# A change to a kernel

A Trainium2 kernel in raw Bass. Each change is traced through the code before it is run; then its result is given, and at the end why.

## The inputs

From the reference program:

~~~python
kernel_name = 'mk_prb_d1_jaxref_r8_b42707'
_drawn_inputs = setup_inputs
def setup_inputs(seed: int=0):
    np.random.seed(seed)
    _w = jnp.asarray
    def _L0_attn_setup():
        import jax, jax.numpy as jnp
        import numpy as np
        B, T, D, R = (4, 256, 128, 32)
        key = jax.random.key(seed)
        kx, ku = jax.random.split(key)
        x = jax.random.normal(kx, (B, T, D), dtype=jnp.float32)
        U = jax.random.normal(ku, (D, R), dtype=jnp.float32) * 0.05
        return {'x': x, 'U': U}
    _L0_attn_in = _L0_attn_setup()
    def _L0_ffn_setup():
        import jax, jax.numpy as jnp
        import numpy as np
        B, S, H = (4, 256, 128)
        E, K = (8, 2)
        I_R, I_S = (4 * H, 8 * H)
        CAP_FACTOR = 1.25
        SCALE = 1.0
        key = jax.random.key(seed)
        ks = jax.random.split(key, 9)
        std = 0.02
        return {'x': jax.random.normal(ks[0], (B, S, H), jnp.float32), 'router_w': std * jax.random.normal(ks[1], (E, H), jnp.float32), 'rg': std * jax.random.normal(ks[2], (E, H, I_R), jnp.float32), 'ru': std * jax.random.normal(ks[3], (E, H, I_R), jnp.float32), 'rd': std * jax.random.normal(ks[4], (E, I_R, H), jnp.float32), 'sg': std * jax.random.normal(ks[5], (H, I_S), jnp.float32), 'su': std * jax.random.normal(ks[6], (H, I_S), jnp.float32), 'sd': std * jax.random.normal(ks[7], (I_S, H), jnp.float32)}
    _L0_ffn_in = _L0_ffn_setup()
    _d = {'L0_attn_x': _L0_attn_in['x'], 'L0_attn_U': _L0_attn_in['U'], 'L0_ffn_router_w': _L0_ffn_in['router_w'], 'L0_ffn_rg': _L0_ffn_in['rg'], 'L0_ffn_ru': _L0_ffn_in['ru'], 'L0_ffn_rd': _L0_ffn_in['rd'], 'L0_ffn_sg': _L0_ffn_in['sg'], 'L0_ffn_su': _L0_ffn_in['su'], 'L0_ffn_sd': _L0_ffn_in['sd']}
    _x0 = _d['L0_attn_x']
    _d['L0_attn_x'] = jax.random.normal(jax.random.fold_in(jax.random.key(seed), 1), (4, 512, 128), dtype=_x0.dtype)
    del _x0
    return _d
def setup_inputs(seed=0):
    import zlib
    import numpy as np
    out = dict(_drawn_inputs(seed))
    spreads = {}
    factors = {'L0_attn_U': 8.0,
     'L0_ffn_router_w': 8.0,
     'L0_ffn_rg': 8.0,
     'L0_ffn_ru': 8.0,
     'L0_ffn_rd': 8.0,
     'L0_ffn_sg': 6.802,
     'L0_ffn_su': 6.762,
     'L0_ffn_sd': 6.765}
    for name, (base, spread) in spreads.items():
        noise = np.random.default_rng([zlib.crc32(name.encode()), seed]).standard_normal(out[name].shape)
        drawn = base * np.exp(spread * noise) if base else spread * noise
        out[name] = jnp.asarray(drawn.astype(out[name].dtype))
    for name, factor in factors.items():
        out[name] = (out[name] * factor).astype(out[name].dtype)
    return out
~~~

## The kernel

This version passes the check below. Parts that the changes do not touch are left out, as marked.

~~~python
from contextlib import ExitStack
import concourse.bass as bass
from concourse import mybir
ALU = mybir.AluOpType
ACT = mybir.ActivationFunctionType
AX_X = mybir.AxisListType.X
F32 = mybir.dt.float32
F32R = mybir.dt.float32r
BF16 = mybir.dt.bfloat16
I32 = mybir.dt.int32
P = 128
LN_EPS = 1e-5
RMS_EPS = 1.1920928955078125e-07
CAP_FACTOR = 1.25
TOP_K = 2
def moe_attention_kernel(nc, x_in, U_in, rw_in, rg_in, ru_in, rd_in, sg_in, su_in, sd_in, out):
    B, S, D = x_in.shape
    R = U_in.shape[1]
    E, _, IR = rg_in.shape
    IS = sg_in.shape[1]
    assert D == P and S == 512 and R == 32 and TOP_K == 2
    T = B * S
    NT = T // P
    TG = S // P
    CAP = max(int(CAP_FACTOR * T / E), 1)
    CR = IR // P
    CS = IS // P
    ZROW = E * CAP
    TAIL = CAP - 2 * P
    assert 0 < TAIL <= P and E <= 8
    EARLY = 2
    ZCH = E * CAP // P
    def block_job(b):
        return b if b == 0 else b + E
    def block_chunk(b):
        return CS * b if b < EARLY else CS * b + CR * E
    def expert_job(e):
        return 1 + e
    def expert_chunk(e):
        return CS * EARLY + CR * e
    slots_dram = nc.dram_tensor("slots_dram", (E * CAP, D), F32).ap()
    eout_dram = nc.dram_tensor("eout_dram", (E * CAP + 1, D), F32).ap()
    x_v = x_in.rearrange("b (t p) d -> b p t d", p=P)
    out_v = out.rearrange("b (t p) d -> b p t d", p=P)
    def slot_rows(dram, e):
        lo = e * CAP
        return (dram[lo:lo + 2 * P, :].rearrange("(p r) d -> p r d", r=2),
                dram[lo + 2 * P:lo + CAP, :])
    with ExitStack() as ctx:
        def sb(name, shape, dt=F32):
            return ctx.enter_context(nc.sbuf_tensor(name, shape, dt))
        def sem(name):
            return ctx.enter_context(nc.semaphore(name))
        acc = sb("acc", [P, NT, D])
        xn = sb("xn", [P, NT, D + 1])
        xnT_hi = sb("xnT_hi", [P, T], F32R)
        xnT_lo = sb("xnT_lo", [P, T], F32R)
        ident = sb("ident", [P, P])
        zeros = sb("zeros", [P, D])
        minus_ones = sb("minus_ones", [P, P])
        tri = sb("tri", [P, P], BF16)
        ones_bf = sb("ones_bf", [P, P], BF16)
# ... lines 63 to 84 left out
        mv = sb("mv", [P, NT, 2])
# ... lines 86 to 90 left out
        rstd = sb("rstd", [P, 2, NT])
        nmr = sb("nmr", [P, NT])
# ... lines 93 to 103 left out
        i2 = sb("i2", [P, NT])
        e2 = sb("e2", [P, NT])
        e2p = sb("e2p", [P, NT])
        wgt = sb("wgt", [P, 2, NT])
        incl = sb("incl", [P, E, NT])
        pos = sb("pos", [P, E, NT])
        over = sb("over", [P, E, NT])
# ... lines 111 to 113 left out
        slot_i = sb("slot_i", [P, 2, NT], I32)
# ... lines 115 to 119 left out
        ew_hi = sb("ew_hi", [P, 2, 2, IR], F32R)
        ew_lo = sb("ew_lo", [P, 2, 2, IR], F32R)
        rd = sb("rd", [P, 3, CR, D])
        xg = sb("xg", [P, 2, 3, D])
        xgT_hi = sb("xgT_hi", [P, 2, CAP], F32R)
        xgT_lo = sb("xgT_lo", [P, 2, CAP], F32R)
        silu = sb("silu", [P, 2, S])
        hid_s = sb("hid_s", [P, 2, CS, S])
        assert CS == 2 * TG and B >= 2
        probs = hid_s[:, 1, :, :].rearrange("p (b j) i -> p b j i", b=2)
        hid_e = sb("hid_e", [P, 2, CR, CAP])
        eo = sb("eo", [P, 2, 3, D])
        got = sb("got", [P, NT, 2, D])
        bank = [ctx.enter_context(nc.psum_tensor(f"bank{i}", [P, 512], F32)) for i in range(8)]
        gate_b = [bank[0], bank[2]]
        up_b = [bank[1], bank[3]]
        down_b = [bank[4], bank[5]]
        turn_b = [bank[6], bank[7]]
# ... lines 138 to 149 left out
        xg_loaded = [sem(f"xg_loaded{i}") for i in range(2)]
        zero_filled = sem("zero_filled")
        scattered = sem("scattered")
        eo_written = [sem(f"eo_written{i}") for i in range(2)]
        eo_last_written = sem("eo_last_written")
        gathered = [sem(f"gathered{t}") for t in range(NT)]
        out_written = sem("out_written")
        pool_step = sem("pool_step")
        consts = sem("consts")
        zeros_set = sem("zeros_set")
        dve_const = sem("dve_const")
        dve_step = sem("dve_step")
        ve_ready = sem("ve_ready")
        root_ready = sem("root_ready")
        rstd_ready, nmr_ready = sem("rstd_ready"), sem("nmr_ready")
        xn_ready = sem("xn_ready")
        xn_ready_act = sem("xn_ready_act")
# ... lines 167 to 184 left out
        block_added, eo_ready = sem("block_added"), sem("eo_ready")
        summed = sem("summed")
        block = ctx.enter_context(nc.Block())
        @block.sync
        def _(sp):
            def load_expert_weights(e, s):
                sp.dma_start(ew_raw[:, s, 0, :], rg_in[e]).then_inc(ew_loaded[s], 16)
                sp.dma_start(ew_raw[:, s, 1, :], ru_in[e]).then_inc(ew_loaded[s], 16)
            def load_down(e, s):
                sp.dma_start(rd[:, s, :, :], rd_in[e].rearrange("(c p) d -> p c d", p=P)
                             ).then_inc(rd_loaded[s], 16)
            def load_slots(e, s):
                main, tail = slot_rows(slots_dram, e)
                sp.dma_start(xg[:, s, 0:2, :], main).then_inc(xg_loaded[s], 16)
                sp.dma_start(xg[0:TAIL, s, 2, :], tail).then_inc(xg_loaded[s], 16)
            sp.dma_start(acc[:, 0:TG, :], x_v[0]).then_inc(x_in_s[0], 16)
            sp.dma_start(rw_raw[:, :], rw_in).then_inc(rw_loaded, 16)
            sp.dma_start(U_raw[:, :], U_in).then_inc(U_loaded, 16)
            for g in range(1, B):
                sp.dma_start(acc[:, TG * g:TG * g + TG, :], x_v[g]).then_inc(x_in_s[g], 16)
            for h in range(2):
                cols = slice(IS // 2 * h, IS // 2 * (h + 1))
                sp.dma_start(sw_raw[:, 0, cols], sg_in[:, cols]).then_inc(sw_loaded[h], 16)
                sp.dma_start(sw_raw[:, 1, cols], su_in[:, cols]).then_inc(sw_loaded[h], 16)
            sp.wait_ge(zeros_set, 1)
            sp.dma_start(slots_dram.rearrange("(p a) d -> p a d", p=P),
                         zeros[:, :].rearrange("p (o d) -> p o d", o=1).to_broadcast([P, ZCH, D])
                         ).then_inc(zero_filled, 16)
            sp.dma_start(eout_dram[ZROW:ZROW + 1, :], zeros[0:1, 0:D]).then_inc(zero_filled, 16)
            sp.dma_start(sd[:, :, :], sd_in.rearrange("(c p) d -> p c d", p=P)).then_inc(sd_loaded, 16)
            for e in range(2):
                load_expert_weights(e, e)
                load_down(e, e)
            sp.wait_ge(scattered, 16 * 2 * NT)
            for e in range(2):
                load_slots(e, e)
            for e in range(E - 2):
                sp.wait_ge(ew_ready, e + 1)
                load_expert_weights(e + 2, e % 2)
                sp.wait_ge(xg_turned, e + 1)
                load_slots(e + 2, e % 2)
                if e >= 1:
                    sp.wait_ge(job_done, expert_job(e - 1) + 1)
                load_down(e + 2, (e + 2) % 3)
            sp.wait_ge(eo_ready, E)
            main, tail = slot_rows(eout_dram, E - 1)
            sp.dma_start(main, eo[:, (E - 1) % 2, 0:2, :]).then_inc(eo_last_written, 16)
            sp.dma_start(tail, eo[0:TAIL, (E - 1) % 2, 2, :]).then_inc(eo_last_written, 16)
            for g in range(B - 1):
                sp.wait_ge(summed, TG * (g + 1))
                sp.dma_start(out_v[g], acc[:, TG * g:TG * g + TG, :]).then_inc(out_written, 16)
            sp.wait_ge(block_added, B)
            sp.dma_start(out_v[B - 1], acc[:, TG * (B - 1):NT, :]).then_inc(out_written, 16)
            sp.wait_ge(out_written, 16 * B)
        @block.gpsimd
        def _(pool):
            steps = [0]
            def after(ins):
                steps[0] += 1
                ins.then_inc(pool_step, 1)
                pool.wait_ge(pool_step, steps[0])
            G = nc.gpsimd
            G.memset(minus_ones[:, :], -1.0)
            after(G.memset(ones_f[:, :], 1.0))
            G.affine_select(out=ident[:, :], in_=ones_f[:, :], compare_op=ALU.is_equal,
                            fill=0.0, base=0, pattern=[[-1, P]], channel_multiplier=1)
# ... lines 251 to 255 left out
            G.affine_select(out=seg[:, :].rearrange("p (e t) -> p e t", e=E),
                            in_=ones_f[:, 0:E * NT].rearrange("p (e t) -> p e t", e=E),
                            compare_op=ALU.is_gt, fill=0.0, base=0,
                            pattern=[[0, E], [1, NT]], channel_multiplier=0).then_inc(consts, 1)
            pool.wait_ge(consts, 1)
            after(G.memset(yL[3 * R:3 * R + 2, :].bitcast(F32), 1.0))
            pool.wait_ge(U_hi_s, 1)
            for j in range(3):
                last = G.tensor_tensor(U_lo[:, j, :], U_raw[:, :], U_hi[:, j, :].bitcast(F32), ALU.subtract)
            last.then_inc(U_ready, 1)
            for i in range(CS // 2):
                cols = slice(2 * P * i, 2 * P * (i + 1))
                pool.wait_ge(sw_hi_s, i + 1)
                G.tensor_tensor(sw_lo[:, :, cols], sw_raw[:, :, cols], sw_hi[:, :, cols].bitcast(F32),
                                ALU.subtract).then_inc(sw_ready, 1)
            pool.wait_ge(zero_filled, 32)
            pool.wait_ge(xn_ready, B)
            pool.wait_ge(xn_ready_act, B)
            pool.wait_ge(slots_ready, 1)
            for t in range(NT):
                for k in range(2):
                    G.indirect_dma_start(
                        slots_dram, bass.IndirectOffsetOnAxis(slot_i[:, k, t:t + 1], 0), xn[:, t, 0:D], None,
                        bounds_check=E * CAP - 1, oob_is_err=False).then_inc(scattered, 16)
            def split_weights(e):
                pool.wait_ge(ew_hi_s, 2 * (e + 1))
                G.tensor_tensor(ew_lo[:, e % 2, :, :], ew_raw[:, e % 2, :, :],
                                ew_hi[:, e % 2, :, :].bitcast(F32), ALU.subtract).then_inc(ew_ready, 1)
            split_weights(0)
            for e in range(E):
                if e + 1 < E:
                    split_weights(e + 1)
                if e >= 1:
                    main, tail = slot_rows(eout_dram, e - 1)
                    pool.wait_ge(eo_ready, e)
                    s = (e - 1) % 2
                    G.dma_start(main, eo[:, s, 0:2, :]).then_inc(eo_written[s], 16)
                    G.dma_start(tail, eo[0:TAIL, s, 2, :]).then_inc(eo_written[s], 16)
            for s in range(2):
                pool.wait_ge(eo_written[s], 32 * ((E - s) // 2))
            pool.wait_ge(eo_last_written, 32)
            for t in range(NT):
                for k in range(2):
                    G.indirect_dma_start(
                        got[:, t, k, :], None, eout_dram, bass.IndirectOffsetOnAxis(slot_i[:, k, t:t + 1], 0),
                        bounds_check=ZROW, oob_is_err=False).then_inc(gathered[t], 16)
        @block.scalar
        def _(act):
            C = nc.scalar
            def root_of(gs):
                ts = slice(TG * gs[0], TG * (gs[-1] + 1))
                act.wait_ge(ve_ready, gs[0] // 2 + 1)
                C.activation(root[:, :, ts], ve[:, :, ts], ACT.Sqrt, scale=0.25).then_inc(root_ready, 1)
            def normalize(g):
                act.wait_ge(nmr_ready, g // 2 + 1)
                for t in range(TG * g + TG // 2, TG * g + TG):
                    last = C.activation(xn[:, t, 0:D], acc[:, t, :], ACT.Identity, bias=nmr[:, t:t + 1],
                                        scale=rstd[:, 0, t:t + 1])
                last.then_inc(xn_ready_act, 1)
            def turned_hi(g):
                act.wait_ge(xnT_turned, g + 1)
                C.copy(xnT_hi[:, S * g:S * g + S], turn_b[g % 2][:, :]).then_inc(xnT_hi_s, 1)
            def y_hi(g):
                cols = slice(S * g, S * g + S)
# ... lines 320 to 340 left out
            def silu_chunk(q, n):
                act.wait_ge(chunk_done, q + 1)
                if q >= 2:
                    act.wait_ge(hid_ready, q - 1)
                C.activation(silu[:, q % 2, 0:n], gate_b[q % 2][:, 0:n], ACT.Silu).then_inc(silu_ready, 1)
            def round_weights(e, w):
                if w == 0:
                    act.wait_ge(ew_loaded[e % 2], 32 * (e // 2 + 1))
                    if e >= 2:
                        act.wait_ge(chunk_done, expert_chunk(e - 1))
                C.copy(ew_hi[:, e % 2, w, :], ew_raw[:, e % 2, w, :]).then_inc(ew_hi_s, 1)
            def slots_hi(e):
                act.wait_ge(xg_turned, e + 1)
                if e >= 2:
                    act.wait_ge(chunk_done, expert_chunk(e - 1))
                C.copy(xgT_hi[:, e % 2, :], turn_b[e % 2][:, 0:CAP]).then_inc(xg_hi_s, 1)
            def expert_out(e):
                act.wait_ge(job_done, expert_job(e) + 1)
                if e >= 2:
                    act.wait_ge(eo_written[e % 2], 32 * (e // 2))
                o = down_b[expert_job(e) % 2]
                C.copy(eo[:, e % 2, 0:2, :], o[:, 0:2 * D].rearrange("p (r d) -> p r d", r=2))
                C.copy(eo[0:TAIL, e % 2, 2, :], o[0:TAIL, 2 * D:3 * D]).then_inc(eo_ready, 1)
            act.wait_ge(U_loaded, 16)
            for j in range(3):
                last = C.copy(U_hi[:, j, :], U_raw[:, :])
            last.then_inc(U_hi_s, 1)
            act.wait_ge(rwT_turned, 1)
            C.copy(rwT[:, 0:E], rw_ps).then_inc(rwT_hi_s, 1)
            def round_shared(i):
# ... lines 371 to 408 left out
            round_weights(0, 0)
            round_weights(0, 1)
            exps(3)
            for c in range(CS):
                silu_chunk(block_chunk(1) + c, S)
            slots_hi(0)
            for e in range(E):
                if e + 1 < E:
# ... lines 417 to 420 left out
                        round_weights(e + 1, c)
                if e >= 1:
                    expert_out(e - 1)
            expert_out(E - 1)
            for b in range(EARLY, B):
                for c in range(CS):
                    silu_chunk(block_chunk(b) + c, S)
        @block.vector
        def _(dve):
            steps = [0]
            V = nc.vector
            def mark(ins):
                steps[0] += 1
                ins.then_inc(dve_step, 1)
            def settle():
                dve.wait_ge(dve_step, steps[0])
            def then(ins):
                mark(ins)
                settle()
            V.memset(zeros[:, :], 0.0).then_inc(zeros_set, 1)
            V.memset(half[:, :], -0.5)
            V.memset(ones_bf[:, :], 1.0)
            V.memset(xn[:, :, D:D + 1], 1.0)
            dve.wait_ge(consts, 1)
            V.tensor_copy(e_ids[:, :], e_ids_i[:, :])
            then(V.tensor_scalar(row97[:, :], part_i[:, :], float(3 * R + 1), -1.0, ALU.is_equal, ALU.mult))
# ... lines 447 to 462 left out
            def rstd_of(gs):
# ... lines 464 to 470 left out
                V.reciprocal(rstd[:, :, ts], nw_c[:, :, ts]).then_inc(rstd_ready, 1)
                dve.wait_ge(rstd_ready, n)
                V.scalar_tensor_tensor(out=nmr[:, ts], in0=mv[:, ts, 0], scalar=-1.0, in1=rstd[:, 0, ts],
                                       op0=ALU.mult, op1=ALU.mult).then_inc(nmr_ready, 1)
            def normalize(g):
                for t in range(TG * g, TG * g + TG // 2):
                    last = V.tensor_scalar(xn[:, t, 0:D], acc[:, t, :], mv[:, t, 0:1], rstd[:, 0, t:t + 1],
                                           ALU.subtract, ALU.mult)
                last.then_inc(xn_ready, 1)
            def turned_lo(g):
                cols = slice(S * g, S * g + S)
                dve.wait_ge(xnT_hi_s, g + 1)
                V.tensor_tensor(xnT_lo[:, cols], turn_b[g % 2][:, :], xnT_hi[:, cols].bitcast(F32),
                                ALU.subtract).then_inc(xnT_ready, 1)
# ... lines 485 to 504 left out
            def per_token(ap):
                return ap.rearrange("p (t o) -> p t o", o=1).to_broadcast([P, NT, E])
            ids = e_ids[:, :].rearrange("p (o e) -> p o e", o=1).to_broadcast([P, NT, E])
            def route_logits():
                dve.wait_ge(lg_copied, 1)
                then(V.tensor_tensor(z2[:, :, :], lg[:, :, 0:E], lg[:, :, E:2 * E], ALU.add))
                then(V.tensor_tensor(z[:, :, :], z2[:, :, :], per_token(rms[:, :]), ALU.mult))
                mark(V.tensor_reduce(m1[:, :], z[:, :, :], AX_X, ALU.max))
            def route_best():
                settle()
                then(V.tensor_tensor(z2[:, :, :], z[:, :, :], per_token(m1[:, :]), ALU.subtract))
                then(V.tensor_scalar(z[:, :, :], z2[:, :, :], -87.5, None, ALU.max))
                mark(V.tensor_scalar(z2[:, :, :], z[:, :, :], 0.0, float(E), ALU.is_lt, ALU.mult))
# ... lines 518 to 556 left out
            def route_weights():
                dve.wait_ge(e2_ready, 1)
                then(V.tensor_scalar(e2p[:, :], e2[:, :], 1.0, None, ALU.add))
                then(V.reciprocal(wgt[:, 0, :], e2p[:, :]))
                then(V.tensor_tensor(wgt[:, 1, :], wgt[:, 0, :], e2[:, :], ALU.mult))
            def y_lo(g):
                cols = slice(S * g, S * g + S)
                ps = turn_b[g % 2]
                dve.wait_ge(y_hi_s, g + 1)
                V.tensor_tensor(yR[R:2 * R, cols], ps[R:2 * R, :], yL[R:2 * R, cols].bitcast(F32),
                                ALU.subtract)
# ... lines 568 to 576 left out
            def add_attention(b, h):
                dve.wait_ge(att_done, 2 * b + h + 1)
                o = down_b[h][:, 0:2 * (D + 1)].rearrange("p (r c) -> p r c", r=2)
                t = TG * b + 2 * h
                then(V.reciprocal(rden[:, t:t + 2], o[:, :, D]))
                for r in range(2):
                    last = V.scalar_tensor_tensor(out=acc[:, t + r, :], in0=o[:, r, 0:D],
                                                  scalar=rden[:, t + r:t + r + 1], in1=acc[:, t + r, :],
                                                  op0=ALU.mult, op1=ALU.add)
                last.then_inc(att_added, 1)
            def mult_chunk(q, n, hid):
                dve.wait_ge(silu_ready, q + 1)
                V.tensor_tensor(hid, up_b[q % 2][:, 0:n], silu[:, q % 2, 0:n], ALU.mult).then_inc(hid_ready, 1)
            def slots_lo(e):
                dve.wait_ge(xg_hi_s, e + 1)
                V.tensor_tensor(xgT_lo[:, e % 2, :], turn_b[e % 2][:, 0:CAP],
                                xgT_hi[:, e % 2, :].bitcast(F32), ALU.subtract).then_inc(xg_ready, 1)
            def block_sum(b):
                dve.wait_ge(job_done, block_job(b) + 1)
                if b == B - 1:
                    dve.wait_ge(summed, NT)
                elif b > 0:
                    dve.wait_ge(att_added, 2 * (b + 1))
                a = acc[:, TG * b:TG * b + TG, :].rearrange("p t d -> p (t d)")
                V.tensor_tensor(a, down_b[block_job(b) % 2][:, :], a, ALU.add).then_inc(block_added, 1)
            def mult_of_block(b, c):
                if b >= 2 and c == 0:
                    dve.wait_ge(job_done, block_job(b - 2) + 1)
                mult_chunk(block_chunk(b) + c, S, hid_s[:, b % 2, c, :])
            def add_gathered(t):
                if t < 3 * TG:
                    dve.wait_ge(block_added, t // TG + 1)
                dve.wait_ge(gathered[t], 32)
                then(V.scalar_tensor_tensor(out=acc[:, t, :], in0=got[:, t, 0, :], scalar=wgt[:, 0, t:t + 1],
                                            in1=acc[:, t, :], op0=ALU.mult, op1=ALU.add))
                V.scalar_tensor_tensor(out=acc[:, t, :], in0=got[:, t, 1, :], scalar=wgt[:, 1, t:t + 1],
                                       in1=acc[:, t, :], op0=ALU.mult, op1=ALU.add).then_inc(summed, 1)
            route_logits()
            mult_of_block(0, 0)
            route_best()
# ... lines 617 to 641 left out
            for b in range(1, B):
                add_attention(b, 0)
                add_attention(b, 1)
            for c in range(CS):
                mult_of_block(1, c)
            slots_lo(0)
            for e in range(E):
                if e + 1 < E:
                    slots_lo(e + 1)
                if e >= 2:
                    dve.wait_ge(job_done, expert_job(e - 2) + 1)
                for c in range(CR):
                    mult_chunk(expert_chunk(e) + c, CAP, hid_e[:, e % 2, c, :])
            for c in range(CS):
                mult_of_block(2, c)
                if c == 0:
                    block_sum(1)
            for c in range(CS):
                mult_of_block(3, c)
                add_gathered(c)
            block_sum(2)
            for t in range(CS, 3 * TG):
                add_gathered(t)
            for t in range(3 * TG, NT):
                add_gathered(t)
            block_sum(3)
        @block.tensor
        def _(pe):
            M = nc.tensor.matmul
# ... lines 671 to 674 left out
            def turn(g):
                pe.wait_ge(xn_ready, g + 1)
                pe.wait_ge(xn_ready_act, g + 1)
                if g >= 2:
                    pe.wait_ge(xnT_ready, g - 1)
                for j in range(TG):
                    last = nc.tensor.transpose(turn_b[g % 2][:, P * j:P * j + P], xn[:, TG * g + j, 0:D],
                                               ident[:, :])
                last.then_inc(xnT_turned, 1)
            def logits(g):
                pe.wait_ge(xnT_ready, g + 1)
                for t in range(TG * g, TG * g + TG):
                    M(lg_ps[:, t, :], xnT_hi[:, P * t:P * t + P], rwT[:, :], start=True, stop=False)
                    last = M(lg_ps[:, t, :], xnT_lo[:, P * t:P * t + P], rwT[:, :], start=False, stop=True)
                last.then_inc(lg_done, 1)
# ... lines 690 to 698 left out
            def norms(g):
                pe.wait_ge(ysq_ready, g + 1)
                M(turn_b[g % 2][3 * R:3 * R + 2, :], half[:, :], ysq[:, S * g:S * g + S], start=True, stop=True
                  ).then_inc(n_done, 1)
# ... lines 703 to 723 left out
            def attend(b, h):
# ... lines 725 to 731 left out
                for i in range(2 * h, 2 * h + 2):
                    for j in range(TG):
                        last = M(down_b[h][:, (D + 1) * (i % 2):(D + 1) * (i % 2 + 1)],
                                 probs[:, b % 2, j, P * i:P * i + P], xn[:, TG * b + j, :],
                                 start=(j == 0), stop=(j == TG - 1))
                last.then_inc(att_done, 1)
            def ranks():
                pe.wait_ge(sel_ready, 1)
                s = sel[:, :, :].rearrange("p e t -> p (e t)")
                M(bank[5][:, rank_cols], tri[:, :], s, start=True, stop=False)
                M(bank[5][:, rank_cols], ones_f[0:1, :], slot0[0:1, :, :].rearrange("p e t -> p (e t)"),
                  start=False, stop=True)
                M(tot_ps, ones_bf[:, :], s, start=True, stop=True).then_inc(rank_done, 1)
# ... lines 745 to 751 left out
            def up_block(b, cs=range(CS)):
                for c in cs:
                    if b == 0:
                        pe.wait_ge(sw_ready, c // 2 + 1)
                    up_chunk(block_chunk(b) + c, S, lambda w: sw_hi[:, w, P * c:P * c + P],
                             lambda w: sw_lo[:, w, P * c:P * c + P],
                             xnT_hi[:, S * b:S * b + S], xnT_lo[:, S * b:S * b + S])
            def bank_free(job):
                if job == 0:
                    pe.wait_ge(rwT_ready, 1)
                elif job <= 2:
                    pe.wait_ge(att_added, 2 * B)
                elif job - 2 <= E:
                    pe.wait_ge(eo_ready, job - 2)
                else:
                    pe.wait_ge(block_added, job - 2 - E + 1)
            def down_block(b):
                job = block_job(b)
                bank_free(job)
                if b == 0:
                    pe.wait_ge(sd_loaded, 16)
                pe.wait_ge(hid_ready, block_chunk(b) + CS)
                for i in range(TG):
                    for c in range(CS):
                        last = M(down_b[job % 2][:, D * i:D * i + D], hid_s[:, b % 2, c, P * i:P * i + P],
                                 sd[:, c, :], start=(c == 0), stop=(c == CS - 1))
                last.then_inc(job_done, 1)
            def turn_slots(e):
                s = e % 2
                pe.wait_ge(xg_loaded[s], 32 * (e // 2 + 1))
                if e >= 2:
                    pe.wait_ge(xg_ready, e - 1)
                for r in range(3):
                    n = P if r < 2 else TAIL
                    last = nc.tensor.transpose(turn_b[s][:, P * r:P * r + n], xg[0:n, s, r, :],
                                               ident[0:n, 0:n])
                last.then_inc(xg_turned, 1)
            def up_expert(e):
                s = e % 2
                pe.wait_ge(ew_ready, e + 1)
                pe.wait_ge(xg_ready, e + 1)
                for c in range(CR):
                    up_chunk(expert_chunk(e) + c, CAP, lambda w: ew_hi[:, s, w, P * c:P * c + P],
                             lambda w: ew_lo[:, s, w, P * c:P * c + P], xgT_hi[:, s, :], xgT_lo[:, s, :])
            def down_expert(e):
                job = expert_job(e)
                bank_free(job)
                pe.wait_ge(rd_loaded[e % 3], 16 * (e // 3 + 1))
                pe.wait_ge(hid_ready, expert_chunk(e) + CR)
                for r in range(3):
                    n = P if r < 2 else TAIL
                    for c in range(CR):
                        last = M(down_b[job % 2][0:n, D * r:D * r + D], hid_e[:, e % 2, c, P * r:P * r + n],
                                 rd[:, e % 3, c, :], start=(c == 0), stop=(c == CR - 1))
                last.then_inc(job_done, 1)
# ... lines 807 to 841 left out
                if b == 0:
                    norms(3)
                attend(b, 1)
            up_block(1)
            turn_slots(0)
            for e in range(E):
                if e + 1 < E:
                    turn_slots(e + 1)
                up_expert(e)
                if e >= 1:
                    down_expert(e - 1)
            down_expert(E - 1)
            down_block(1)
            up_block(2)
            up_block(3)
            down_block(2)
            down_block(3)
_INS = ['L0_attn_x', 'L0_attn_U', 'L0_ffn_router_w', 'L0_ffn_rg', 'L0_ffn_ru', 'L0_ffn_rd',
        'L0_ffn_sg', 'L0_ffn_su', 'L0_ffn_sd']
_OUTS = [((4, 512, 128), 'float32')]
def kernel(**inputs):
# ... lines 863 to 868 left out
    for name in _INS:
        a = _np.ascontiguousarray(inputs[name])
        arrays[f"in_{name}_dram"] = a
        args.append(nc.dram_tensor(f"in_{name}_dram", a.shape, _mybir.dt.from_np(a.dtype), kind="ExternalInput").ap())
    for i, (shape, dtype) in enumerate(_OUTS):
        dt = _mybir.dt.from_np(_np.dtype(dtype))
        args.append(nc.dram_tensor(f"out_{i}_dram", shape, dt, kind="ExternalOutput").ap())
    moe_attention_kernel(nc, *args)
    r = _run(nc, [arrays], core_ids=[0])
    got = tuple(r.results[0][f"out_{i}_dram"] for i in range(len(_OUTS)))
    return got[0]
~~~

## The check

Each version is built for the chip and then run in the instruction-level simulator with its race detector on. The run must end, and the outputs must be finite and agree with the reference within bounds. A version can fail by a data race, a semaphore race, a deadlock, NaN or inf, wrong values, a read of memory that it has not written, or a refusal by the build. The simulator fills memory that was never written with NaN and refuses most reads of bytes that still belong to an earlier tile.

## Change 1, to the kernel above

~~~diff
--- before.py
+++ after.py
@@ -28,35 +28,36 @@
     ZROW = E * CAP
     TAIL = CAP - 2 * P
     assert 0 < TAIL <= P and E <= 8
-    EARLY = 2
-    ZCH = E * CAP // P
+    EARLY = B - 1
+    RW = D + 2
+    XB = 5
     def block_job(b):
-        return b if b == 0 else b + E
+        return b if b < EARLY else b + E
     def block_chunk(b):
         return CS * b if b < EARLY else CS * b + CR * E
     def expert_job(e):
-        return 1 + e
+        return EARLY + e
     def expert_chunk(e):
         return CS * EARLY + CR * e
-    slots_dram = nc.dram_tensor("slots_dram", (E * CAP, D), F32).ap()
-    eout_dram = nc.dram_tensor("eout_dram", (E * CAP + 1, D), F32).ap()
+    slots_dram = nc.dram_tensor("slots_dram", (E * CAP, RW), F32).ap()
+    routed_dram = nc.dram_tensor("routed_dram", (2 * T, D), F32).ap()
     x_v = x_in.rearrange("b (t p) d -> b p t d", p=P)
     out_v = out.rearrange("b (t p) d -> b p t d", p=P)
-    def slot_rows(dram, e):
-        lo = e * CAP
-        return (dram[lo:lo + 2 * P, :].rearrange("(p r) d -> p r d", r=2),
-                dram[lo + 2 * P:lo + CAP, :])
+    routed_v = routed_dram.rearrange("(k b t p) d -> k b p t d", k=2, b=B, p=P)
     with ExitStack() as ctx:
         def sb(name, shape, dt=F32):
             return ctx.enter_context(nc.sbuf_tensor(name, shape, dt))
         def sem(name):
             return ctx.enter_context(nc.semaphore(name))
         acc = sb("acc", [P, NT, D])
-        xn = sb("xn", [P, NT, D + 1])
+        row1 = sb("row1", [P, NT, RW + 1])
+        row2 = sb("row2", [P, NT, RW])
+        xn = row1[:, :, 2:RW]
+        xn_ones = row1[:, :, 2:RW + 1]
         xnT_hi = sb("xnT_hi", [P, T], F32R)
         xnT_lo = sb("xnT_lo", [P, T], F32R)
         ident = sb("ident", [P, P])
-        zeros = sb("zeros", [P, D])
+        fill = sb("fill", [P, RW])
         minus_ones = sb("minus_ones", [P, P])
         tri = sb("tri", [P, P], BF16)
         ones_bf = sb("ones_bf", [P, P], BF16)
@@ -104,7 +105,6 @@
         i2 = sb("i2", [P, NT])
         e2 = sb("e2", [P, NT])
         e2p = sb("e2p", [P, NT])
-        wgt = sb("wgt", [P, 2, NT])
         incl = sb("incl", [P, E, NT])
         pos = sb("pos", [P, E, NT])
         over = sb("over", [P, E, NT])
@@ -120,7 +120,7 @@
         ew_hi = sb("ew_hi", [P, 2, 2, IR], F32R)
         ew_lo = sb("ew_lo", [P, 2, 2, IR], F32R)
         rd = sb("rd", [P, 3, CR, D])
-        xg = sb("xg", [P, 2, 3, D])
+        xg = sb("xg", [P, XB, 3, RW])
         xgT_hi = sb("xgT_hi", [P, 2, CAP], F32R)
         xgT_lo = sb("xgT_lo", [P, 2, CAP], F32R)
         silu = sb("silu", [P, 2, S])
@@ -129,7 +129,7 @@
         probs = hid_s[:, 1, :, :].rearrange("p (b j) i -> p b j i", b=2)
         hid_e = sb("hid_e", [P, 2, CR, CAP])
         eo = sb("eo", [P, 2, 3, D])
-        got = sb("got", [P, NT, 2, D])
+        routed = [row1[:, :, 2:RW], row2[:, :, 2:RW]]
         bank = [ctx.enter_context(nc.psum_tensor(f"bank{i}", [P, 512], F32)) for i in range(8)]
         gate_b = [bank[0], bank[2]]
         up_b = [bank[1], bank[3]]
@@ -151,12 +151,15 @@
         zero_filled = sem("zero_filled")
         scattered = sem("scattered")
         eo_written = [sem(f"eo_written{i}") for i in range(2)]
-        eo_last_written = sem("eo_last_written")
-        gathered = [sem(f"gathered{t}") for t in range(NT)]
+        routed_loaded = [sem(f"routed_loaded{g}") for g in range(B)]
+        row2_copied = sem("row2_copied")
+        routed_zeroed = sem("routed_zeroed")
         out_written = sem("out_written")
         pool_step = sem("pool_step")
         consts = sem("consts")
-        zeros_set = sem("zeros_set")
+        fill_set, fill_zeroed = sem("fill_set"), sem("fill_zeroed")
+        numbered = sem("numbered")
+        wgt_ready = sem("wgt_ready")
         dve_const = sem("dve_const")
         dve_step = sem("dve_step")
         ve_ready = sem("ve_ready")
@@ -194,9 +197,10 @@
                 sp.dma_start(rd[:, s, :, :], rd_in[e].rearrange("(c p) d -> p c d", p=P)
                              ).then_inc(rd_loaded[s], 16)
             def load_slots(e, s):
-                main, tail = slot_rows(slots_dram, e)
-                sp.dma_start(xg[:, s, 0:2, :], main).then_inc(xg_loaded[s], 16)
-                sp.dma_start(xg[0:TAIL, s, 2, :], tail).then_inc(xg_loaded[s], 16)
+                rows = slots_dram[e * CAP:(e + 1) * CAP, :]
+                sp.dma_start(xg[:, e % XB, 0:2, :], rows[0:2 * P, :].rearrange("(p r) d -> p r d", r=2)
+                             ).then_inc(xg_loaded[s], 16)
+                sp.dma_start(xg[0:TAIL, e % XB, 2, :], rows[2 * P:CAP, :]).then_inc(xg_loaded[s], 16)
             sp.dma_start(acc[:, 0:TG, :], x_v[0]).then_inc(x_in_s[0], 16)
             sp.dma_start(rw_raw[:, :], rw_in).then_inc(rw_loaded, 16)
             sp.dma_start(U_raw[:, :], U_in).then_inc(U_loaded, 16)
@@ -206,15 +210,21 @@
                 cols = slice(IS // 2 * h, IS // 2 * (h + 1))
                 sp.dma_start(sw_raw[:, 0, cols], sg_in[:, cols]).then_inc(sw_loaded[h], 16)
                 sp.dma_start(sw_raw[:, 1, cols], su_in[:, cols]).then_inc(sw_loaded[h], 16)
-            sp.wait_ge(zeros_set, 1)
+            sp.wait_ge(fill_set, 1)
+            sp.wait_ge(fill_zeroed, 1)
             sp.dma_start(slots_dram.rearrange("(p a) d -> p a d", p=P),
-                         zeros[:, :].rearrange("p (o d) -> p o d", o=1).to_broadcast([P, ZCH, D])
+                         fill[:, :].rearrange("p (o d) -> p o d", o=1).to_broadcast([P, E * CAP // P, RW])
                          ).then_inc(zero_filled, 16)
-            sp.dma_start(eout_dram[ZROW:ZROW + 1, :], zeros[0:1, 0:D]).then_inc(zero_filled, 16)
             sp.dma_start(sd[:, :, :], sd_in.rearrange("(c p) d -> p c d", p=P)).then_inc(sd_loaded, 16)
+            sp.wait_ge(xn_ready, B)
+            sp.wait_ge(xn_ready_act, B)
+            sp.dma_start(row2[:, :, 2:RW], xn).then_inc(row2_copied, 16)
             for e in range(2):
                 load_expert_weights(e, e)
                 load_down(e, e)
+            sp.dma_start(routed_dram.rearrange("(p a) d -> p a d", p=P),
+                         fill[:, 2:RW].rearrange("p (o d) -> p o d", o=1).to_broadcast([P, 2 * T // P, D])
+                         ).then_inc(routed_zeroed, 16)
             sp.wait_ge(scattered, 16 * 2 * NT)
             for e in range(2):
                 load_slots(e, e)
@@ -222,16 +232,21 @@
                 sp.wait_ge(ew_ready, e + 1)
                 load_expert_weights(e + 2, e % 2)
                 sp.wait_ge(xg_turned, e + 1)
+                if e + 2 >= XB:
+                    before = e + 2 - XB
+                    sp.wait_ge(eo_written[before % 2], 48 * (before // 2 + 1))
                 load_slots(e + 2, e % 2)
                 if e >= 1:
                     sp.wait_ge(job_done, expert_job(e - 1) + 1)
                 load_down(e + 2, (e + 2) % 3)
-            sp.wait_ge(eo_ready, E)
-            main, tail = slot_rows(eout_dram, E - 1)
-            sp.dma_start(main, eo[:, (E - 1) % 2, 0:2, :]).then_inc(eo_last_written, 16)
-            sp.dma_start(tail, eo[0:TAIL, (E - 1) % 2, 2, :]).then_inc(eo_last_written, 16)
+            for i in range(2):
+                sp.wait_ge(eo_written[i], 48 * ((E - i + 1) // 2))
+            for g in range(B):
+                for k in range(2):
+                    sp.dma_start(routed[k][:, TG * g:TG * g + TG, :], routed_v[k, g]
+                                 ).then_inc(routed_loaded[g], 16)
             for g in range(B - 1):
-                sp.wait_ge(summed, TG * (g + 1))
+                sp.wait_ge(summed, g + 1)
                 sp.dma_start(out_v[g], acc[:, TG * g:TG * g + TG, :]).then_inc(out_written, 16)
             sp.wait_ge(block_added, B)
             sp.dma_start(out_v[B - 1], acc[:, TG * (B - 1):NT, :]).then_inc(out_written, 16)
@@ -244,6 +259,8 @@
                 ins.then_inc(pool_step, 1)
                 pool.wait_ge(pool_step, steps[0])
             G = nc.gpsimd
+            G.iota(fill[:, 1:2].bitcast(I32), pattern=[[0, 1]], base=2 * T, channel_multiplier=0
+                   ).then_inc(fill_set, 1)
             G.memset(minus_ones[:, :], -1.0)
             after(G.memset(ones_f[:, :], 1.0))
             G.affine_select(out=ident[:, :], in_=ones_f[:, :], compare_op=ALU.is_equal,
@@ -259,6 +276,8 @@
                             pattern=[[0, E], [1, NT]], channel_multiplier=0).then_inc(consts, 1)
             pool.wait_ge(consts, 1)
             after(G.memset(yL[3 * R:3 * R + 2, :].bitcast(F32), 1.0))
+            G.iota(row1[:, :, 1].bitcast(I32), pattern=[[P, NT]], base=0, channel_multiplier=1)
+            G.iota(row2[:, :, 1].bitcast(I32), pattern=[[P, NT]], base=T, channel_multiplier=1)
             pool.wait_ge(U_hi_s, 1)
             for j in range(3):
                 last = G.tensor_tensor(U_lo[:, j, :], U_raw[:, :], U_hi[:, j, :].bitcast(F32), ALU.subtract)
@@ -268,37 +287,36 @@
                 pool.wait_ge(sw_hi_s, i + 1)
                 G.tensor_tensor(sw_lo[:, :, cols], sw_raw[:, :, cols], sw_hi[:, :, cols].bitcast(F32),
                                 ALU.subtract).then_inc(sw_ready, 1)
-            pool.wait_ge(zero_filled, 32)
+            pool.wait_ge(zero_filled, 16)
             pool.wait_ge(xn_ready, B)
             pool.wait_ge(xn_ready_act, B)
+            pool.wait_ge(row2_copied, 16)
+            pool.wait_ge(wgt_ready, 1)
             pool.wait_ge(slots_ready, 1)
             for t in range(NT):
-                for k in range(2):
+                for k, row in enumerate((row1, row2)):
                     G.indirect_dma_start(
-                        slots_dram, bass.IndirectOffsetOnAxis(slot_i[:, k, t:t + 1], 0), xn[:, t, 0:D], None,
+                        slots_dram, bass.IndirectOffsetOnAxis(slot_i[:, k, t:t + 1], 0), row[:, t, 0:RW], None,
                         bounds_check=E * CAP - 1, oob_is_err=False).then_inc(scattered, 16)
             def split_weights(e):
                 pool.wait_ge(ew_hi_s, 2 * (e + 1))
                 G.tensor_tensor(ew_lo[:, e % 2, :, :], ew_raw[:, e % 2, :, :],
                                 ew_hi[:, e % 2, :, :].bitcast(F32), ALU.subtract).then_inc(ew_ready, 1)
+            def write_routed(e):
+                pool.wait_ge(eo_ready, e + 1)
+                for r in range(3):
+                    n = P if r < 2 else TAIL
+                    G.indirect_dma_start(
+                        routed_dram, bass.IndirectOffsetOnAxis(xg[0:n, e % XB, r, 1:2].bitcast(I32), 0),
+                        eo[0:n, e % 2, r, :], None,
+                        bounds_check=2 * T - 1, oob_is_err=False).then_inc(eo_written[e % 2], 16)
             split_weights(0)
+            split_weights(1)
+            pool.wait_ge(routed_zeroed, 16)
             for e in range(E):
-                if e + 1 < E:
-                    split_weights(e + 1)
-                if e >= 1:
-                    main, tail = slot_rows(eout_dram, e - 1)
-                    pool.wait_ge(eo_ready, e)
-                    s = (e - 1) % 2
-                    G.dma_start(main, eo[:, s, 0:2, :]).then_inc(eo_written[s], 16)
-                    G.dma_start(tail, eo[0:TAIL, s, 2, :]).then_inc(eo_written[s], 16)
-            for s in range(2):
-                pool.wait_ge(eo_written[s], 32 * ((E - s) // 2))
-            pool.wait_ge(eo_last_written, 32)
-            for t in range(NT):
-                for k in range(2):
-                    G.indirect_dma_start(
-                        got[:, t, k, :], None, eout_dram, bass.IndirectOffsetOnAxis(slot_i[:, k, t:t + 1], 0),
-                        bounds_check=ZROW, oob_is_err=False).then_inc(gathered[t], 16)
+                write_routed(e)
+                if e + 2 < E:
+                    split_weights(e + 2)
         @block.scalar
         def _(act):
             C = nc.scalar
@@ -309,7 +327,7 @@
             def normalize(g):
                 act.wait_ge(nmr_ready, g // 2 + 1)
                 for t in range(TG * g + TG // 2, TG * g + TG):
-                    last = C.activation(xn[:, t, 0:D], acc[:, t, :], ACT.Identity, bias=nmr[:, t:t + 1],
+                    last = C.activation(xn[:, t, :], acc[:, t, :], ACT.Identity, bias=nmr[:, t:t + 1],
                                         scale=rstd[:, 0, t:t + 1])
                 last.then_inc(xn_ready_act, 1)
             def turned_hi(g):
@@ -357,10 +375,12 @@
             def expert_out(e):
                 act.wait_ge(job_done, expert_job(e) + 1)
                 if e >= 2:
-                    act.wait_ge(eo_written[e % 2], 32 * (e // 2))
-                o = down_b[expert_job(e) % 2]
-                C.copy(eo[:, e % 2, 0:2, :], o[:, 0:2 * D].rearrange("p (r d) -> p r d", r=2))
-                C.copy(eo[0:TAIL, e % 2, 2, :], o[0:TAIL, 2 * D:3 * D]).then_inc(eo_ready, 1)
+                    act.wait_ge(eo_written[e % 2], 48 * (e // 2))
+                for r in range(3):
+                    n = P if r < 2 else TAIL
+                    last = C.activation(eo[0:n, e % 2, r, :], down_b[expert_job(e) % 2][0:n, D * r:D * r + D],
+                                        ACT.Copy, scale=xg[0:n, e % XB, r, 0:1])
+                last.then_inc(eo_ready, 1)
             act.wait_ge(U_loaded, 16)
             for j in range(3):
                 last = C.copy(U_hi[:, j, :], U_raw[:, :])
@@ -409,8 +429,9 @@
             round_weights(0, 0)
             round_weights(0, 1)
             exps(3)
-            for c in range(CS):
-                silu_chunk(block_chunk(1) + c, S)
+            for b in range(1, EARLY):
+                for c in range(CS):
+                    silu_chunk(block_chunk(b) + c, S)
             slots_hi(0)
             for e in range(E):
                 if e + 1 < E:
@@ -421,10 +442,10 @@
                         round_weights(e + 1, c)
                 if e >= 1:
                     expert_out(e - 1)
-            expert_out(E - 1)
-            for b in range(EARLY, B):
-                for c in range(CS):
-                    silu_chunk(block_chunk(b) + c, S)
+            for c in range(CS):
+                silu_chunk(block_chunk(B - 1) + c, S)
+                if c == 1:
+                    expert_out(E - 1)
         @block.vector
         def _(dve):
             steps = [0]
@@ -437,10 +458,11 @@
             def then(ins):
                 mark(ins)
                 settle()
-            V.memset(zeros[:, :], 0.0).then_inc(zeros_set, 1)
+            V.memset(fill[:, 0:1], 0.0)
+            V.memset(fill[:, 2:RW], 0.0).then_inc(fill_zeroed, 1)
             V.memset(half[:, :], -0.5)
             V.memset(ones_bf[:, :], 1.0)
-            V.memset(xn[:, :, D:D + 1], 1.0)
+            V.memset(row1[:, :, RW:RW + 1], 1.0)
             dve.wait_ge(consts, 1)
             V.tensor_copy(e_ids[:, :], e_ids_i[:, :])
             then(V.tensor_scalar(row97[:, :], part_i[:, :], float(3 * R + 1), -1.0, ALU.is_equal, ALU.mult))
@@ -474,7 +496,7 @@
                                        op0=ALU.mult, op1=ALU.mult).then_inc(nmr_ready, 1)
             def normalize(g):
                 for t in range(TG * g, TG * g + TG // 2):
-                    last = V.tensor_scalar(xn[:, t, 0:D], acc[:, t, :], mv[:, t, 0:1], rstd[:, 0, t:t + 1],
+                    last = V.tensor_scalar(xn[:, t, :], acc[:, t, :], mv[:, t, 0:1], rstd[:, 0, t:t + 1],
                                            ALU.subtract, ALU.mult)
                 last.then_inc(xn_ready, 1)
             def turned_lo(g):
@@ -557,8 +579,8 @@
             def route_weights():
                 dve.wait_ge(e2_ready, 1)
                 then(V.tensor_scalar(e2p[:, :], e2[:, :], 1.0, None, ALU.add))
-                then(V.reciprocal(wgt[:, 0, :], e2p[:, :]))
-                then(V.tensor_tensor(wgt[:, 1, :], wgt[:, 0, :], e2[:, :], ALU.mult))
+                then(V.reciprocal(row1[:, :, 0], e2p[:, :]))
+                V.tensor_tensor(row2[:, :, 0], row1[:, :, 0], e2[:, :], ALU.mult).then_inc(wgt_ready, 1)
             def y_lo(g):
                 cols = slice(S * g, S * g + S)
                 ps = turn_b[g % 2]
@@ -594,7 +616,7 @@
             def block_sum(b):
                 dve.wait_ge(job_done, block_job(b) + 1)
                 if b == B - 1:
-                    dve.wait_ge(summed, NT)
+                    dve.wait_ge(summed, B)
                 elif b > 0:
                     dve.wait_ge(att_added, 2 * (b + 1))
                 a = acc[:, TG * b:TG * b + TG, :].rearrange("p t d -> p (t d)")
@@ -603,14 +625,14 @@
                 if b >= 2 and c == 0:
                     dve.wait_ge(job_done, block_job(b - 2) + 1)
                 mult_chunk(block_chunk(b) + c, S, hid_s[:, b % 2, c, :])
-            def add_gathered(t):
-                if t < 3 * TG:
-                    dve.wait_ge(block_added, t // TG + 1)
-                dve.wait_ge(gathered[t], 32)
-                then(V.scalar_tensor_tensor(out=acc[:, t, :], in0=got[:, t, 0, :], scalar=wgt[:, 0, t:t + 1],
-                                            in1=acc[:, t, :], op0=ALU.mult, op1=ALU.add))
-                V.scalar_tensor_tensor(out=acc[:, t, :], in0=got[:, t, 1, :], scalar=wgt[:, 1, t:t + 1],
-                                       in1=acc[:, t, :], op0=ALU.mult, op1=ALU.add).then_inc(summed, 1)
+            def add_routed(g):
+                if g < B - 1:
+                    dve.wait_ge(block_added, g + 1)
+                dve.wait_ge(routed_loaded[g], 32)
+                ts = slice(TG * g, TG * g + TG)
+                then(V.tensor_tensor(acc[:, ts, :], routed[0][:, ts, :], acc[:, ts, :], ALU.add))
+                V.tensor_tensor(acc[:, ts, :], routed[1][:, ts, :], acc[:, ts, :], ALU.add
+                                ).then_inc(summed, 1)
             route_logits()
             mult_of_block(0, 0)
             route_best()
@@ -642,8 +664,11 @@
             for b in range(1, B):
                 add_attention(b, 0)
                 add_attention(b, 1)
-            for c in range(CS):
-                mult_of_block(1, c)
+            for b in range(1, EARLY):
+                for c in range(CS):
+                    mult_of_block(b, c)
+                    if b >= 2 and c == 0:
+                        block_sum(b - 1)
             slots_lo(0)
             for e in range(E):
                 if e + 1 < E:
@@ -652,19 +677,13 @@
                     dve.wait_ge(job_done, expert_job(e - 2) + 1)
                 for c in range(CR):
                     mult_chunk(expert_chunk(e) + c, CAP, hid_e[:, e % 2, c, :])
+                    if e == 0 and c == 0:
+                        block_sum(EARLY - 1)
             for c in range(CS):
-                mult_of_block(2, c)
-                if c == 0:
-                    block_sum(1)
-            for c in range(CS):
-                mult_of_block(3, c)
-                add_gathered(c)
-            block_sum(2)
-            for t in range(CS, 3 * TG):
-                add_gathered(t)
-            for t in range(3 * TG, NT):
-                add_gathered(t)
-            block_sum(3)
+                mult_of_block(B - 1, c)
+            for g in range(B):
+                add_routed(g)
+            block_sum(B - 1)
         @block.tensor
         def _(pe):
             M = nc.tensor.matmul
@@ -678,7 +697,7 @@
                 if g >= 2:
                     pe.wait_ge(xnT_ready, g - 1)
                 for j in range(TG):
-                    last = nc.tensor.transpose(turn_b[g % 2][:, P * j:P * j + P], xn[:, TG * g + j, 0:D],
+                    last = nc.tensor.transpose(turn_b[g % 2][:, P * j:P * j + P], xn[:, TG * g + j, :],
                                                ident[:, :])
                 last.then_inc(xnT_turned, 1)
             def logits(g):
@@ -732,7 +751,7 @@
                 for i in range(2 * h, 2 * h + 2):
                     for j in range(TG):
                         last = M(down_b[h][:, (D + 1) * (i % 2):(D + 1) * (i % 2 + 1)],
-                                 probs[:, b % 2, j, P * i:P * i + P], xn[:, TG * b + j, :],
+                                 probs[:, b % 2, j, P * i:P * i + P], xn_ones[:, TG * b + j, :],
                                  start=(j == 0), stop=(j == TG - 1))
                 last.then_inc(att_done, 1)
             def ranks():
@@ -761,10 +780,10 @@
                     pe.wait_ge(rwT_ready, 1)
                 elif job <= 2:
                     pe.wait_ge(att_added, 2 * B)
-                elif job - 2 <= E:
-                    pe.wait_ge(eo_ready, job - 2)
+                elif job - 2 < EARLY:
+                    pe.wait_ge(block_added, job - 1)
                 else:
-                    pe.wait_ge(block_added, job - 2 - E + 1)
+                    pe.wait_ge(eo_ready, job - 1 - EARLY)
             def down_block(b):
                 job = block_job(b)
                 bank_free(job)
@@ -783,7 +802,7 @@
                     pe.wait_ge(xg_ready, e - 1)
                 for r in range(3):
                     n = P if r < 2 else TAIL
-                    last = nc.tensor.transpose(turn_b[s][:, P * r:P * r + n], xg[0:n, s, r, :],
+                    last = nc.tensor.transpose(turn_b[s][:, P * r:P * r + n], xg[0:n, e % XB, r, 2:RW],
                                                ident[0:n, 0:n])
                 last.then_inc(xg_turned, 1)
             def up_expert(e):
@@ -842,20 +861,23 @@
                 if b == 0:
                     norms(3)
                 attend(b, 1)
-            up_block(1)
+            for b in range(1, EARLY):
+                up_block(b)
+                if b >= 2:
+                    down_block(b - 1)
             turn_slots(0)
             for e in range(E):
                 if e + 1 < E:
                     turn_slots(e + 1)
                 up_expert(e)
-                if e >= 1:
+                if e == 0:
+                    down_block(EARLY - 1)
+                else:
                     down_expert(e - 1)
+            up_block(B - 1, range(0, 2))
             down_expert(E - 1)
-            down_block(1)
-            up_block(2)
-            up_block(3)
-            down_block(2)
-            down_block(3)
+            up_block(B - 1, range(2, CS))
+            down_block(B - 1)
 _INS = ['L0_attn_x', 'L0_attn_U', 'L0_ffn_router_w', 'L0_ffn_rg', 'L0_ffn_ru', 'L0_ffn_rd',
         'L0_ffn_sg', 'L0_ffn_su', 'L0_ffn_sd']
 _OUTS = [((4, 512, 128), 'float32')]
~~~

### Trace

1. Hunks in the diff's order, with B=4, T=2048, NT=16, TG=4, E=8, CAP=320, TAIL=64, CR=4, CS=8.
   - Constants: EARLY goes 2→3; RW=130 and XB=5 are new; `block_job`, `expert_job` and the chunk numbering move.
   - DRAM: slot rows widen to 130 columns; `routed_dram` [4096,128] replaces `eout_dram`.
   - SBUF: `row1`, `row2`, `fill` and a five-slot `xg` arrive; `got`, `wgt` and `zeros` go.
   - Semaphores: `routed_loaded`, `row2_copied`, `routed_zeroed`, `fill_*` and `wgt_ready` arrive; `numbered` is declared.
   - SP: fill and zero DMAs, the `row2` copy, five-slot loads, routed loads, `summed` counted per block.
   - Pool: iotas, scatter of whole rows, `write_routed`, new order of `split_weights`.
   - ACT: `expert_out` scales by `xg[...,0:1]`; blocks 1 and 2 precede the experts, block 3 follows.
   - DVE: weights go into the rows; `add_routed`; `block_sum` calls move.
   - PE: `xn_ones`, `bank_free`, and the order of `up_block`, `down_block` and experts.

2. Space. Added: `row1` 8384, `row2` 8320, `xg` 7800, `fill` 520 bytes. Removed: old `xn` 8256, `got` 16384, old `xg` 3072, `wgt` 128, `zeros` 512. The net is 3328 bytes less per partition.

3. Numbering. Chunks: block 0 has 0–7, block 1 has 8–15, block 2 has 16–23, expert e has 24+4e onward, block 3 has 56–63. Jobs: blocks 0,1,2 are 0,1,2; expert e is 3+e; block 3 is 11. PE issues `down_block(1)`, `down_block(2)`, experts 0–7, `down_block(3)`, so `job_done` rises in job order. Block 0's call is in left-out lines.

4. Is `bank_free` right for the new jobs? Job 3 (bank 5) waits `block_added` 2, meaning block 1's sum. Job 4 waits 3, meaning block 2. Job 5 takes the else arm: `eo_ready` 1, expert 0, which was job 3. Job 11 waits `eo_ready` 7, expert 6, which was job 9. Each names the last reader of its own bank.

5. Does a `fill` row leave garbage? Column 0 is memset to 0.0, column 1 gets iota 4096, columns 2–129 get zero, and SP waits on both semaphores. An unfilled slot then carries index 4096 against `bounds_check=2 * T - 1` = 4095 and is dropped, and `routed_dram` is zeroed before Pool passes `pool.wait_ge(routed_zeroed, 16)`. Every row read later has been written.

6. Are the iota columns of `row1`/`row2` complete before the scatter DMA reads them? Pool waits on no semaphore attached to them. However, the later `sw_lo` operations increment `sw_ready`; PE's `up_block(0)` waits on it, ACT's silu follows, and DVE's `mult_of_block(0, 0)` waits `silu_ready` before routing ends. The Trainium skill gives GPSIMD a per-core strict FIFO queue, so `sw_ready` stands behind the iotas, provided `slots_ready` is incremented in the left-out routing lines after that point.

7. `xg` slot reuse. At SP e=3, slots for expert 5 go into buffer 0; the wait is `eo_written[0]` ≥ 48, expert 0's three DMAs. Expert 2's increments on that semaphore cannot come early, since `expert_out(2)` itself waits 48. At e=5 expert 7 takes buffer 2 and waits `eo_written[0]` ≥ 96. The final waits are 48·4 = 192 for both parities, matching four experts each.

8. Pool order. `write_routed(0)` needs `expert_out(0)`, which ACT reaches after expert 1's silu chunks; those need `split_weights(1)`, issued before the loop. In the middle, `split_weights(e)` follows `write_routed(e-2)`, whose `expert_out(e-2)` precedes expert e's silu on ACT. No cycle appears there.

9. The moved `block_sum` calls. DVE now runs
   `mult_of_block(b, c)` / `if b >= 2 and c == 0: block_sum(b - 1)`.
   For b=2, c=0 this is chunk 16, then `block_sum(1)`, whose first line is `dve.wait_ge(job_done, block_job(b) + 1)`, that is `job_done` ≥ 2. PE runs `up_block(b)` / `if b >= 2: down_block(b - 1)`: all eight chunks 16–23 of block 2, and only then `down_block(1)`, which brings `job_done` to 2. Can PE finish chunks 16–23 while DVE has multiplied only up to chunk 16?

10. Chunk q writes `gate_b[q % 2]` and `up_b[q % 2]`, two buffers each. DVE's `mult_chunk` reads `up_b[q % 2]` and increments `hid_ready`. Chunk 19 would overwrite bank 3, which holds chunk 17's up product; chunk 17 is multiplied only in `mult_of_block(2, 1)`, behind the blocked `block_sum(1)`. With chunks 0–16 multiplied, `hid_ready` stands at 17; freeing chunk 17's bank takes 18.

11. The body of `up_chunk` is left out. Does some wait there hold PE? No printed line between consecutive chunks does: `up_block` waits only on `sw_ready`, and only for b=0; `up_expert` waits once per expert. The kernel before the change passes the race detector while running `up_block(2)` and `up_block(3)` back to back on these four banks, so an order from DVE's read of chunk q−2 to PE's write of chunk q must come from `up_chunk`. That body is untouched by the diff.

12. ACT gives no relief: `silu_chunk` for q=19 waits `hid_ready` ≥ 18 as well, by `act.wait_ge(hid_ready, q - 1)`. The cycle is: PE at chunk 19 waits for chunk 17's multiplication; DVE waits for `job_done` 2; `job_done` 2 needs `down_block(1)`, behind chunk 19 on PE's in-order queue. Job 1's only other source would be a second `down_block(1)`; the old code's printed call at the end was the one being moved, and the left-out lines are unchanged.

13. Did the old code have this shape? There `down_block(1)` was issued before `up_block(2)`, so `block_sum(1)` after chunk c=0 had its job ahead of it. The new code keeps the DVE position but moves the PE job behind the chunks.

14. The same shape recurs at expert 0: DVE does chunk 24, then `block_sum(EARLY - 1)` waits `job_done` ≥ 3, while PE issues `down_block(2)` after `up_expert(0)`, chunks 24–27. Chunk 27 needs chunk 25 multiplied, so that would block too.

15. At the tail, `up_block(B - 1, range(0, 2))`, `down_expert(7)`, then chunks 58–63, with ACT's `expert_out(7)` after chunk 57's silu. PE reaches `down_expert(7)` after two chunks, so this part is consistent.

16. Weighing. Space, slot reuse, bank reuse and the fill rows hold up. The cycle of steps 9–12 has no dependence on timing: in-order queues on PE and DVE meet it on every schedule, before any expert runs. Its one unseen link is the bank wait in `up_chunk`, which the two-buffer scheme requires; without it the outcome would be a race on banks 1 and 3. The forecast is that the run does not end.

Verdict before the run: it deadlocks (chance of passing: 5 in 100).

### Result

The version deadlocked.

~~~text
DeadlockException: Deadlock detected!
simulate(): machine quiescent with 41 timeline(s) still parked — deadlock:
  core 0 I-1028: parked on SemWait { wait: SyncWait { sync_type: semaphore, id: 179, ant_name: Some("job_done"), wait_mode: sem_ge_imm, wait_value: Some(2), wait_reg: None }, receive_overhead_ns: 11 }
  core 0 I-1606: parked on SemWait { wait: SyncWait { sync_type: semaphore, id: 178, ant_name: Some("hid_ready"), wait_mode: sem_ge_imm, wait_value: Some(18), wait_reg: None }, receive_overhead_ns: 29 }
~~~

## Trying a fix

Steps 9–12 found this fault: `job_done` 2 is `block_sum(1)`, and `hid_ready` 18 is the chunk-19 wait. The message prints two of 41 parked waits. Each sum must follow its block's last multiplication; step 14's twin needs the same. Moving the sums keeps PE's new order.

~~~diff
--- before.py
+++ after.py
@@ -668,5 +668,5 @@
                 for c in range(CS):
                     mult_of_block(b, c)
-                    if b >= 2 and c == 0:
+                    if b >= 2 and c == CS - 1:
                         block_sum(b - 1)
             slots_lo(0)
@@ -678,5 +678,5 @@
                 for c in range(CR):
                     mult_chunk(expert_chunk(e) + c, CAP, hid_e[:, e % 2, c, :])
-                    if e == 0 and c == 0:
+                    if e == 0 and c == CR - 1:
                         block_sum(EARLY - 1)
             for c in range(CS):
~~~

Chunks 16–23 and 24–27 are now multiplied before DVE waits for jobs 1 and 2, so PE reaches both down products. Expert 0's down product waits for `block_added` 2, which the first moved sum supplies without needing it. The main risk is a fault hidden behind the deadlock, such as the order of the row iotas before the scatter; the printed counts and the chain through `sw_ready` make that less likely than a pass. Chance of passing: 83 in 100.

The patched version passed the check.

The pass confirms that the two moves together remove the deadlock; neither was run alone, and the patched version was not run on a chip. It cures the fault and gives up only DVE's early sums. "Each sum must follow its block's last multiplication" is false: `block_sum(1)` already followed block 1's, and by step 10's two-buffer rule `c == 5` and `c == 1` would likely do. PE's `down_block` calls could move forward instead.

## Why change 1 failed

The rule comes from the code: a wait must not precede, on its own queue, work that its producer needs. Before the change `block_sum(1)` also followed one chunk of block 2, but PE issued `down_block(1)` before `up_block(2)`. The waits are ordinary semaphores, and the Trainium skill's page on debugging hangs lists unsatisfiable waits as a cause of kernel hangs, so a chip would hang too.

The trace in hindsight. Steps 9 to 12 decided it, and they hold. Step 11 rested on the left-out `up_chunk`, inferring its bank wait; the deadlock shows that PE was held, since without a hold it would have gone on to `down_block(1)`, but the wait itself stands in lines that are not printed. Steps 6 and 8 also lean on left-out routing and ACT lines. Step 14's second cycle was never reached, because the first stops the run earlier; the patched version removes both, so its pass does not show the second one alone. That pass also supports steps 4, 5, 7 and 15 in the simulator.

To carry over. When a change moves a wait, or the job that it awaits, on an in-order queue, check that nothing needed by that job, or by the work ahead of it on its queue, stands behind the wait. Where that work runs through a fixed number of buffers, count how many chunks must still be issued before the job against how many buffers the waiting queue has released.
